# A change to a kernel

A Trainium2 kernel in raw Bass. Each change is traced through the code before it is run; then its result is given, and at the end why.

## The inputs

From the reference program:

~~~python
kernel_name = 'mk_seq_postln_d1_jaxref_r4_98ecc4'
~~~

The reference program's inputs, by name, type and shape:

~~~text
L0_attn_hidden: float32 [8, 512, 512]
L0_attn_time_decay: float32 [512]
L0_attn_time_first: float32 [512]
L0_attn_time_mix_key: float32 [1, 1, 512]
L0_attn_time_mix_value: float32 [1, 1, 512]
L0_attn_time_mix_receptance: float32 [1, 1, 512]
L0_attn_Wk: float32 [512, 512]
L0_attn_Wv: float32 [512, 512]
L0_attn_Wr: float32 [512, 512]
L0_attn_Wo: float32 [512, 512]
L0_ffn_router_w: float32 [8, 512]
L0_ffn_down_w: float32 [8, 16, 512]
L0_ffn_up_w: float32 [8, 512, 16]
~~~

## The kernel

This version passes the check below. Parts that the changes do not touch are left out, as marked.

~~~python
import math
from contextlib import ExitStack
import concourse.bass as bass
from concourse import mybir
F32 = mybir.dt.float32
F32R = mybir.dt.float32r
ALU = mybir.AluOpType
ACT = mybir.ActivationFunctionType
AX = mybir.AxisListType
NB, T, H = 8, 512, 512
C = H // 128
NT = T // 128
E, I = 8, 16
EI = E * I
HD = EI + E
U = NB * C
LAST = NB - 1
NEG = -1e38
EPS = 1e-5
NKT = 4
NRW = 8
CLIP = 22.0
E_CLIP = math.exp(-CLIP)
TABLES = "natural_log_exp_and_others"
def rwkv_moe_postln(nc, x, xt, vec, wk, wv, wr, wo, dr, up, tri, out):
    with ExitStack() as ctx:
        def sb(name, shape, dt=F32):
            return ctx.enter_context(nc.sbuf_tensor(name, shape, dt))
        def bank(name):
            return ctx.enter_context(nc.psum_tensor(name, [128, 512], F32))
        def sem(name):
            return ctx.enter_context(nc.semaphore(name))
        WKH, WKL = sb("WKH", [128, C, H], F32R), sb("WKL", [128, C, H], F32R)
        WVH, WVL = sb("WVH", [128, C, H], F32R), sb("WVL", [128, C, H], F32R)
        WRH, WRL = sb("WRH", [128, C, H], F32R), sb("WRL", [128, C, H], F32R)
        WO = sb("WO", [128, C, H])
        DR = sb("DR", [128, C, HD])
        UP = sb("UP", [128, H])
        IDN = sb("IDN", [128, 128])
        TRI = sb("TRI", [128, E * E])
        VEC = sb("VEC", [128, 5, C])
        CST = sb("CST", [128, 4, C])
        XT = sb("XT", [128, C, T + 1])
        XN = [sb(f"XN{i}", [128, NT, H]) for i in range(2)]
        D = sb("D", [128, C, T])
        KT = [sb(f"KT{i}", [128, T]) for i in range(NKT)]
        KH, KL = sb("KH", [128, C, T], F32R), sb("KL", [128, C, T], F32R)
        VH, VL = sb("VH", [128, C, T], F32R), sb("VL", [128, C, T], F32R)
        RH, RL = sb("RH", [128, C, T], F32R), sb("RL", [128, C, T], F32R)
        M = sb("M", [128, T + 1])
        EX = [sb(f"EX{i}", [128, 2, T]) for i in range(2)]
        NUM, DEN = sb("NUM", [128, T + 1]), sb("DEN", [128, T + 1])
        NU, DQ = sb("NU", [128, T]), sb("DQ", [128, T])
        SCR = sb("SCR", [128, C, T])
        RW = [sb(f"RW{i}", [128, T]) for i in range(NRW)]
        X1T = sb("X1T", [128, C, T])
        HS = [sb(f"HS{i}", [128, NT, HD]) for i in range(2)]
        AGT = sb("AGT", [128, T])
        GS = sb("GS", [128, 3, NT * E])
        GM = sb("GM", [128, 3, NT])
        SUM1, SQ1, LV1, RS1, NM1 = (sb(n + "1", [128, 3 * NT]) for n in ("SUM", "SQ", "LV", "RS", "NM"))
        ST, MV = sb("ST", [128, 5, 6]), sb("MV", [128, 5, 2])
        SUM2, SQ2, LV2, RS2, NM2 = (sb(n + "2", [128, 3 * NT]) for n in ("SUM", "SQ", "LV", "RS", "NM"))
        PK = [bank("PK0"), bank("PK1")]
        PV, PR = bank("PV"), bank("PR")
        PP, PH, PT, PU = bank("PP"), bank("PH"), bank("PT"), bank("PU")
        TD, NTD, CC, QB = (CST[:, i, :] for i in range(4))
        JUNK = SCR[:, 3, :]
        def full(b, which, c):
            if b == 0:
                early = [AGT[:, :], UP[:, :]] + [h[:, :, :].rearrange("p n h -> p (n h)")[:, 0:T] for h in HS]
                return (SCR[:, c, :], RW[C + c][:, :], early[c])[which]
            if which == 2:
                return D[:, c, :]
            return KT[(C * (2 * (b - 1) + which) + c) % NKT][:, :]
        def xn_at(t):
            b, n = divmod(t, NT)
            return XT[:, n, 1:T + 1] if b == LAST else XN[b % 2][:, n, :]
        def col(t):
            b, n = divmod(t, NT)
            i = NT * (2 if b == LAST else b % 2) + n
            return slice(i, i + 1)
        STEPS = [(b, 0, NT) for b in range(LAST)] + [(LAST, 0, NT // 2), (LAST, NT // 2, NT)]
        spare = EX[1][:, :, :].rearrange("p a t -> p (a t)")
        def step_of(t):
            b, n = divmod(t, NT)
            return b + (b == LAST and n >= NT // 2)
        class Part:
            def __init__(self, k):
# ... lines 90 to 98 left out
                self.hs = hs[:, lo:hi, :]
                self.gs = [gs[:, i, E * lo:E * hi] for i in range(3)]
                self.gm = [gm[:, i, lo:hi] for i in range(3)]
                self.agt = (DQ if tail else AGT)[:, 128 * lo:128 * hi]
                self.turned_at = ((PK[0], PH)[lo // 2] if tail else PU)[:, 0:128 * (hi - lo)]
            def tiled(self, a):
                return a.rearrange("p (n h) -> p n h", n=self.n)
        PARTS = [Part(k) for k in range(len(STEPS))]
        def tail_bank(t, *banks):
            return banks[t % NT][:, :]
        def projected_at(t):
            return tail_bank(t, PP, PT, PK[0], PH) if t // NT == LAST else PP[:, :]
        def turned_at(t):
            return tail_bank(t, PK[1], PV, PK[1], PV) if t // NT == LAST else PT[:, :]
        def x1t_at(t):
            b, n = divmod(t, NT)
            if b == LAST:
                return D[:, :, 128 * n:128 * n + 128]
            return X1T[:, 2 + t % 2, :].rearrange("p (c t) -> p c t", c=C)
        def hidden_at(t):
            return ((PR, PP)[t % 2] if t // NT == LAST else PH)[:, 0:HD]
        def up_at(t):
            return tail_bank(t, PT, PU, PK[1], PV) if t // NT == LAST else PU[:, :]
        MEASURED = [NT * (LAST - 2) + 3, NT * (LAST - 1) + 1, NT * (LAST - 1) + 3, NT * LAST + 1, NT * LAST + 3]
        def squared(t):
            return t + 1 - sum(m <= t for m in MEASURED)
        def hs_at(t):
            p = PARTS[step_of(t)]
            return p.hs[:, t - p.tiles[0], :]
        def sems(names):
            return {n: sem("s_" + n) for n in names.split()}
        q = sems("vec ws00 ws01 ws02 ws10 ws11 ws12 ws20 ws21 ws22 wo dr up tri out0 out1 out2 out3 xt0 xt1 xt2 xt3 xn0 xn1 xn2 xn3 xm0 xm1 xm2 xm3 "
                 "cm idn etd td cc hw lwk lw z0 d0 "
                 "d kt hi lo k v r kc vc rc m w rl eb ea eq den p num bb c e rr t g ln f rw "
                 "wo_ res sq1 lv1 rs1 nm1 nrp tr x1t h hc gx gm gd gr gs gw gt ge gq ga gk gg "
                 "sa se sl sg sh agd agt agc up_ res2 st2 mv2 sq2 lv2 rs2 nm2 nrm2")
        block = ctx.enter_context(nc.Block())
        SLOTS = range(U)
        def tiles_of(s):
            if s < C:
                return []
            if s < C * LAST:
                return [s - C]
            return list(range(NT * (LAST - 1), NT * LAST))[2 * (s - C * LAST):2 * (s - C * LAST) + 2]
        def batch(b):
            return 0 <= b < NB
        def gated(s):
            if s == U - 1:
                return LAST - 1
            return s // C - 2 if s % C == 1 and batch(s // C - 2) else None
        @block.sync
        def _(eng):
            def load_xt(b, c):
                if b:
                    eng.wait_ge(q["kt"], 3 * C * (b - 1) + 2 * C + c + 1)
                eng.dma_start(XT[:, c, 1:T + 1], xt[b, 128 * c:128 * c + 128, :]).then_inc(q[f"xt{c}"], 16)
            def load_xn(b, n):
                if b == LAST:
                    eng.wait_ge(q["kt"], 3 * C * NB)
                    eng.dma_start(XT[:, n, 1:T + 1], x[b, 128 * n:128 * n + 128, :]).then_inc(q[f"xt{n}"], 16)
                    return
                if b >= 2:
                    eng.wait_ge(q[f"out{n}"], 16 * (b - 1))
                eng.dma_start(XN[b % 2][:, n, :], x[b, 128 * n:128 * n + 128, :])\
                   .then_inc(q[f"x{'nm'[b % 2]}{n}"], 16)
            def store(b, n):
                eng.wait_ge(q["nrm2"], NT * b + n + 1)
                eng.dma_start(out[b, 128 * n:128 * n + 128, :], xn_at(NT * b + n)).then_inc(q[f"out{n}"], 16)
            def load_w(dst, src, s, lo=0, hi=H):
                eng.dma_start(dst[:, :, lo:hi], src.rearrange("(c p) n -> p c n", p=128)[:, :, lo:hi])\
                   .then_inc(q[s], 16)
            eng.dma_start(VEC[:, :, :], vec).then_inc(q["vec"], 16)
            for c in range(C):
                load_xt(0, c)
            for i, (lo, hi) in enumerate(((0, 128), (128, 256), (256, H))):
                load_w(X1T, wk, f"ws0{i}", lo, hi)
                load_w(XN[0], wv, f"ws1{i}", lo, hi)
                load_w(XN[1], wr, f"ws2{i}", lo, hi)
            for c in range(C):
                load_xt(1, c)
            load_w(WO, wo, "wo")
            load_w(DR, dr, "dr", 0, HD)
            eng.dma_start(TRI[:, :], tri).then_inc(q["tri"], 16)
            for i in range(2):
                eng.wait_ge(q["lw"], i + 1)
                eng.wait_ge(q["vr"[i]], C)
                for n in range(NT):
                    load_xn(i, n)
            eng.dma_start(UP[:, :], up).then_inc(q["up"], 16)
            for c in range(C):
                load_xt(2, c)
            for b in range(1, LAST):
                for n in range(2 if b >= 2 else 0):
                    store(b - 2, n)
                for n in range(2 if b >= 2 else 0):
                    load_xn(b, n)
                for c in range(C):
                    if b + 2 <= LAST:
                        load_xt(b + 2, c)
                    elif b == LAST - 1:
                        load_xn(LAST, c)
                for n in range(2, NT if b >= 2 else 0):
                    store(b - 2, n)
                for n in range(2, NT if b >= 2 else 0):
                    load_xn(b, n)
            for b in range(LAST - 2, NB):
                for n in range(NT):
                    store(b, n)
            for n in range(NT):
                eng.wait_ge(q[f"out{n}"], 16 * NB)
        @block.tensor
        def _(eng):
            def whole(dst, stage, u, which):
                o = slice(128 * u, 128 * u + 128)
                eng.wait_ge(q[f"ws{which}{min(u, 2)}"], 16)
                for c in range(C):
                    if u == 0:
                        eng.wait_ge(q["kt"], C * which + c + 1)
                    last = eng.matmul(dst[:, :], stage[:, c, o], full(0, which, c), start=(c == 0), stop=(c == C - 1))
                return last
# ... lines 219 to 237 left out
            def key(u):
                if u >= 2:
                    eng.wait_ge(q["num"], u - 1)
                last = split(PK[u % 2], (WKH, WKL), KH, KL, u, 0, "kc") if u >= C else whole(PK[u % 2], X1T, u, 0)
                last.then_inc(q["k"], 1)
            def value(u):
                eng.wait_ge(q["c"], u)
                last = split(PV, (WVH, WVL), VH, VL, u, 1, "vc") if u >= C else whole(PV, XN[0], u, 1)
                last.then_inc(q["v"], 1)
            def rec(u):
                eng.wait_ge(q["rw"], u)
                last = split(PR, (WRH, WRL), RH, RL, u, 2, "rc") if u >= C else whole(PR, XN[1], u, 2)
                last.then_inc(q["r"], 1)
            def projected(t, chunks):
                b, n = divmod(t, NT)
                for c in chunks:
                    last = eng.matmul(projected_at(t), RW[(C * b + c) % NRW][:, 128 * n:128 * n + 128], WO[:, c, :],
                                      start=(c == 0), stop=(c == C - 1))
                return last
            def project(t):
                b, n = divmod(t, NT)
                if n == 0:
                    eng.wait_ge(q["rw"], C * (b + 1))
                if t == 0:
                    eng.wait_ge(q["wo"], 16)
                else:
                    eng.wait_ge(q["res"], t)
                projected(t, range(C)).then_inc(q["wo_"], 1)
            def project_most(t):
                n = t % NT
                eng.wait_ge(q["rw"], U - 1)
                if n == 0:
                    eng.wait_ge(q["res"], NT * LAST)
                elif n == 1:
                    eng.wait_ge(q["x1t"], NT * LAST)
                elif n == 2:
                    eng.wait_ge(q["num"], U - 1)
                else:
                    eng.wait_ge(q["hc"], NT * LAST)
                projected(t, range(C - 1))
            def project_rest(t):
                eng.wait_ge(q["rw"], U)
                projected(t, range(C - 1, C)).then_inc(q["wo_"], 1)
            def turn(t):
                b, n = divmod(t, NT)
                if t == 0:
                    eng.wait_ge(q["idn"], 1)
                elif b < LAST:
                    eng.wait_ge(q["x1t"], t)
                elif n == 0:
                    eng.wait_ge(q["num"], U)
                elif n == 1:
                    eng.wait_ge(q["c"], U)
                else:
                    eng.wait_ge(q["x1t"], t - 1)
                eng.wait_ge(q["nrp"], t + 1)
                for c in range(C):
                    last = eng.transpose(turned_at(t)[:, 128 * c:128 * c + 128],
                                         xn_at(t)[:, 128 * c:128 * c + 128], IDN[:, :])
                last.then_inc(q["tr"], 1)
            def hidden(t):
                b, n = divmod(t, NT)
                if t == 0:
                    eng.wait_ge(q["dr"], 16)
                if b == LAST and n == 0:
                    eng.wait_ge(q["rw"], U)
                elif b == LAST and n == 1:
                    eng.wait_ge(q["res"], NT * LAST + 1)
                elif b == LAST:
                    eng.wait_ge(q["hc"], t - 1)
                elif t:
                    eng.wait_ge(q["hc"], t)
                eng.wait_ge(q["x1t"], t + 1)
                for c in range(C):
                    last = eng.matmul(hidden_at(t), x1t_at(t)[:, c, :], DR[:, c, :],
                                      start=(c == 0), stop=(c == C - 1))
                last.then_inc(q["h"], 1)
            def ffn_turn(k):
                p = PARTS[k]
                eng.wait_ge(q["agd"], k + 1)
                if p.b == LAST:
                    eng.wait_ge(q["res"], NT * LAST + 3 + k - LAST)
                else:
                    eng.wait_ge(q["res2"], NT * k)
                for n in range(p.n):
                    o = slice(128 * n, 128 * n + 128)
                    last = eng.transpose(p.turned_at[:, o], p.s2[:, o], IDN[:, :])
                last.then_inc(q["agt"], 1)
            def ffn_up(t):
                b, n = divmod(t, NT)
                k = step_of(t)
                o = 128 * (t - PARTS[k].tiles[0])
                if t == 0:
                    eng.wait_ge(q["up"], 16)
                eng.wait_ge(q["agc"], k + 1)
                if b == LAST and n == 0:
                    eng.wait_ge(q["res"], t + 2)
                elif b == LAST and n >= 2:
                    eng.wait_ge(q["x1t"], t + 1)
                else:
                    eng.wait_ge(q["res2"], t)
                eng.matmul(up_at(t), PARTS[k].agt[:, o:o + 128], UP[:, :],
                           start=True, stop=True).then_inc(q["up_"], 1)
            eng.wait_ge(q["z0"], 1)
            for _ in range(5):
                eng.matmul(PP[:, :], RW[0][:, 0:128], RW[0][:, :], start=True, stop=True)
            key(0)
            key(1)
            value(0)
            for s in SLOTS:
                b, j = divmod(s, C)
                t2, t3 = NT * (b - 2), NT * (b - 3)
# ... lines 350 to 352 left out
                if j == 3 and s < U - 1 and batch(b - 2):
                    ffn_up(t2 + 1)
                if j == 0 and batch(b - 3):
                    ffn_up(t3 + 3)
                if j == 0:
                    for t in now[:1]:
# ... lines 359 to 380 left out
                if j == 2 and s < U - 2 and batch(b - 2):
                    ffn_up(t2)
            t5, t6, t7 = (NT * (LAST - i) for i in (2, 1, 0))
            project_most(t7)
            hidden(t6 + 3)
            project_most(t7 + 1)
            ffn_up(t5)
            project_most(t7 + 2)
            project_most(t7 + 3)
            for n in range(NT):
                project_rest(t7 + n)
            ffn_up(t5 + 1)
            turn(t7)
            ffn_up(t5 + 2)
            turn(t7 + 1)
            hidden(t7)
            turn(t7 + 2)
            hidden(t7 + 1)
            turn(t7 + 3)
            ffn_up(t5 + 3)
            hidden(t7 + 2)
            hidden(t7 + 3)
            ffn_turn(LAST - 1)
            for n in range(NT):
                ffn_up(t6 + n)
            ffn_turn(LAST)
            ffn_up(t7)
            ffn_up(t7 + 1)
            ffn_turn(LAST + 1)
            ffn_up(t7 + 2)
            ffn_up(t7 + 3)
        @block.scalar
        def _(eng):
            eng.preload_act_table_set(TABLES)
            def act(s, *a, **k):
                eng.activation(*a, **k).then_inc(q[s], 1)
            def decay_gates(u):
                j, w, ex = u % C, PK[u % 2], EX[u % 2]
                eng.wait_ge(q["w"], u + 1)
                if u >= 2:
                    eng.wait_ge(q["num"], u - 1)
                    eng.wait_ge(q["bb"], u - 1)
                    eng.wait_ge(q["e"], u - 1)
                if u == 0:
                    eng.wait_ge(q["cc"], 2)
                act("rl", ex[:, 0, :], w[:, :], ACT.Relu, scale=-1.0)
                act("rl", ex[:, 1, :], w[:, :], ACT.Relu, bias=QB[:, j:j + 1], scale=-1.0)
                act("rl", w[:, :], w[:, :], ACT.Relu)
            def decay_exps(u):
                w, ex = PK[u % 2], EX[u % 2]
                eng.wait_ge(q["rl"], 3 * u + 1)
                act("eb", ex[:, 0, :], ex[:, 0, :], ACT.Exp, scale=-1.0)
                eng.wait_ge(q["rl"], 3 * u + 3)
                act("ea", w[:, :], w[:, :], ACT.Exp, scale=-1.0)
                act("eq", ex[:, 1, :], ex[:, 1, :], ACT.Exp, bias=CLIP, scale=-1.0)
            def receptance(u):
                eng.wait_ge(q["r"], u + 1)
                act("rr", PR[:, :], PR[:, :], ACT.Relu, bias=CLIP)
                eng.wait_ge(q["rr"], u + 1)
                act("t", PR[:, :], PR[:, :], ACT.Exp, scale=-1.0)
            def log_g(u):
                eng.wait_ge(q["g"], u + 1)
                act("ln", PR[:, :], PR[:, :], ACT.Ln, scale=math.exp(CLIP))
            def factor(u):
                eng.wait_ge(q["ln"], u + 1)
                act("f", PR[:, :], PR[:, :], ACT.Exp, scale=-1.0)
            def highs(b, which, chunks=range(C)):
                high, done, freed = ((KH, "k", "kc"), (VH, "v", "vc"), (RH, "r", "rc"))[which]
                for c in chunks:
                    eng.wait_ge(q["kt"], C * (3 * b + which) + c + 1)
                    if b > 1 and c < C - 1:
                        eng.wait_ge(q[freed], (C - 1) * (b - 2) + c + 1)
                    elif b > 1:
                        eng.wait_ge(q[done], C * b)
                    act("hi", high[:, c, :], full(b, which, c), ACT.Copy)
            def spread(t):
                eng.wait_ge(q["res"], t + 1)
                act("sq1", JUNK, xn_at(t), ACT.Square, bias=SUM1[:, col(t)], scale=-float(H),
                    accum_out=SQ1[:, col(t)])
                eng.wait_ge(q["sq1"], t + 1)
                act("lv1", LV1[:, col(t)], SQ1[:, col(t)], ACT.Ln, bias=EPS, scale=float(H) ** -3)
                eng.wait_ge(q["lv1"], t + 1)
                act("rs1", RS1[:, col(t)], LV1[:, col(t)], ACT.Exp, scale=-0.5)
            def spread2(t):
                if t in MEASURED:
                    i = MEASURED.index(t)
                    eng.wait_ge(q["mv2"], i + 1)
                    act("lv2", LV2[:, col(t)], MV[:, i, 1:2], ACT.Ln, bias=EPS)
                else:
                    eng.wait_ge(q["res2"], t + 1)
                    act("sq2", JUNK, xn_at(t), ACT.Square, bias=SUM2[:, col(t)], scale=-float(H),
                        accum_out=SQ2[:, col(t)])
                    eng.wait_ge(q["sq2"], squared(t))
                    act("lv2", LV2[:, col(t)], SQ2[:, col(t)], ACT.Ln, bias=EPS, scale=float(H) ** -3)
                eng.wait_ge(q["lv2"], t + 1)
                act("rs2", RS2[:, col(t)], LV2[:, col(t)], ACT.Exp, scale=-0.5)
            def turned(t):
                eng.wait_ge(q["tr"], t + 1)
                if t == NT * LAST:
                    eng.wait_ge(q["lo"], 3 * C * LAST)
                elif 2 <= t < NT * LAST:
                    eng.wait_ge(q["h"], t - 1)
                act("x1t", x1t_at(t), turned_at(t).rearrange("p (c t) -> p c t", c=C), ACT.Copy)
            def hidden_copy(t):
                eng.wait_ge(q["h"], t + 1)
                act("hc", hs_at(t), hidden_at(t), ACT.Copy)
            def ffn_in(k):
                p = PARTS[k]
                eng.wait_ge(q["hc"], p.tiles[-1] + 1)
                eng.wait_ge(q["agd"], min(k, LAST))
                act("sa", p.tiled(p.s1), p.hs[:, :, 0:EI], ACT.Relu, bias=CLIP)
                eng.wait_ge(q["gd"], k + 1)
                act("gx", p.gs[0], p.gs[0], ACT.Exp)
                eng.wait_ge(q["sa"], k + 1)
                act("se", p.s1, p.s1, ACT.Exp, scale=-1.0)
                eng.wait_ge(q["se"], k + 1)
                act("sl", p.s1, p.s1, ACT.Ln, bias=1.0, scale=math.exp(CLIP))
                eng.wait_ge(q["sl"], k + 1)
                act("sg", p.s1, p.s1, ACT.Exp, scale=-1.0)
            def ffn_out(k):
                p = PARTS[k]
                eng.wait_ge(q["agt"], k + 1)
                eng.wait_ge(q["up_"], NT * min(k, LAST - 1))
                act("agc", p.agt, p.turned_at, ACT.Copy)
            eng.wait_ge(q["vec"], 16)
            act("etd", NTD, VEC[:, 0, :], ACT.Exp)
            def high_weights(i):
                stage, high = ((X1T, WKH), (XN[0], WVH), (XN[1], WRH))[i]
                for n in range(3):
                    eng.wait_ge(q[f"ws{i}{n}"], 16)
                act("hw", high[:, :, :], stage[:, :, :], ACT.Copy)
# ... lines 512 to 514 left out
            for s in SLOTS:
# ... lines 516 to 546 left out
                for t in past[1:]:
                    turned(t)
                if s < U - 1:
                    decay_exps(s + 1)
# ... lines 551 to 554 left out
                if j == 0 and batch(b - 3):
                    spread2(t3 + 3)
                if j == 3 and s < U - 1 and batch(b - 2):
                    spread2(t2 + 1)
                for t in now[:1]:
                    spread(t)
                if s == 3:
                    highs(1, 2)
                for t in past[1:] if s < U - 2 else []:
                    hidden_copy(t)
            t5, t6, t7 = (NT * (LAST - i) for i in (2, 1, 0))
            ffn_in(LAST - 1)
            spread2(t5)
            spread(t7)
            spread(t7 + 1)
            spread2(t5 + 1)
            spread(t7 + 2)
            turned(t7)
            spread(t7 + 3)
            turned(t7 + 1)
            hidden_copy(t7)
            turned(t7 + 2)
            hidden_copy(t7 + 1)
            turned(t7 + 3)
            ffn_in(LAST)
            hidden_copy(t7 + 2)
            hidden_copy(t7 + 3)
            ffn_out(LAST - 1)
            spread2(t5 + 2)
            ffn_in(LAST + 1)
            spread2(t5 + 3)
            spread2(t6)
            ffn_out(LAST)
            spread2(t6 + 1)
            spread2(t6 + 2)
            ffn_out(LAST + 1)
            spread2(t6 + 3)
            for n in range(NT):
                spread2(t7 + n)
        @block.vector
        def _(eng):
            def scan_max(u):
                j = u % C
                eng.wait_ge(q["k"], u + 1)
                eng.wait_ge(q["w"], u)
                eng.tensor_tensor_scan(M[:, 1:T + 1], TD[:, j:j + 1].to_broadcast([128, T]), PK[u % 2][:, :], NEG,
                                       ALU.add, ALU.max).then_inc(q["m"], 1)
            def lead(u):
                j, pk = u % C, PK[u % 2]
                eng.wait_ge(q["m"], u + 1)
                eng.scalar_tensor_tensor(out=pk[:, :], in0=pk[:, :], scalar=NTD[:, j:j + 1],
                                         in1=M[:, 0:T], op0=ALU.add, op1=ALU.subtract).then_inc(q["w"], 1)
            def scan_den(u):
                eng.wait_ge(q["eb"], u + 1)
                eng.wait_ge(q["ea"], u + 1)
                eng.wait_ge(q["e"], u)
                eng.tensor_tensor_scan(DEN[:, 1:T + 1], PK[u % 2][:, :], EX[u % 2][:, 0, :], 0.0, ALU.mult, ALU.add)\
                   .then_inc(q["den"], 1)
            def value_kept(u):
                b = EX[u % 2][:, 0, :]
                eng.wait_ge(q["v"], u + 1)
                eng.wait_ge(q["den"], u + 1)
                eng.tensor_tensor(b, b, PV[:, :], ALU.mult).then_inc(q["p"], 1)
            def value_now(u):
                eng.wait_ge(q["eq"], u + 1)
                eng.wait_ge(q["p"], u + 1)
                eng.tensor_tensor(PV[:, :], EX[u % 2][:, 1, :], PV[:, :], ALU.mult).then_inc(q["bb"], 1)
            def scan_num(u):
                eng.wait_ge(q["p"], u + 1)
                eng.wait_ge(q["c"], u)
                eng.tensor_tensor_scan(NUM[:, 1:T + 1], PK[u % 2][:, :], EX[u % 2][:, 0, :], 0.0, ALU.mult, ALU.add)\
                   .then_inc(q["num"], 1)
            def numerator(u):
                eng.wait_ge(q["num"], u + 1)
                eng.wait_ge(q["bb"], u + 1)
                eng.wait_ge(q["rw"], u)
                eng.tensor_tensor(NU[:, :], NUM[:, 0:T], PV[:, :], ALU.add).then_inc(q["c"], 1)
            def gate(u):
                eng.wait_ge(q["e"], u + 1)
                eng.wait_ge(q["t"], u + 1)
                eng.scalar_tensor_tensor(out=PR[:, :], in0=PR[:, :], scalar=E_CLIP, in1=DQ[:, :],
                                         op0=ALU.add, op1=ALU.mult).then_inc(q["g"], 1)
            def weigh(u):
                eng.wait_ge(q["f"], u + 1)
                eng.wait_ge(q["c"], u + 1)
                if u >= NRW:
                    eng.wait_ge(q["wo_"], NT * ((u - NRW) // C + 1))
                eng.tensor_tensor(RW[u % NRW][:, :], NU[:, :], PR[:, :], ALU.mult).then_inc(q["rw"], 1)
            def mix(b, which, c):
                if b:
                    eng.wait_ge(q["d"], C // 2 + C * (b - 1) + c + 1)
                else:
                    eng.wait_ge(q["d0" if c % 2 else "d"], c // 2 + 1)
                if b and which < 2:
                    i = C * (2 * (b - 1) + which) + c
                    if i >= NKT:
                        eng.wait_ge(q["lo"], C * (3 * ((i - NKT) // (2 * C))) + (i - NKT) % (2 * C) + 1)
                eng.scalar_tensor_tensor(out=full(b, which, c), in0=D[:, c, :], scalar=VEC[:, 2 + which, c:c + 1],
                                         in1=XT[:, c, 0:T], op0=ALU.mult, op1=ALU.add).then_inc(q["kt"], 1)
            def mixes(b, which, *chunks):
                if batch(b):
                    for c in chunks:
                        mix(b, which, c)
            def residual(t):
                b, n = divmod(t, NT)
                if b == LAST:
                    eng.wait_ge(q[f"xt{n}"], 16 * (NB + 1))
                else:
                    eng.wait_ge(q[f"x{'nm'[b % 2]}{n}"], 16 * (b // 2 + 1))
                eng.wait_ge(q["wo_"], t + 1)
                eng.scalar_tensor_tensor(out=xn_at(t), in0=projected_at(t), scalar=1.0, in1=xn_at(t), op0=ALU.mult,
                                         op1=ALU.add, accum_out=SUM1[:, col(t)]).then_inc(q["res"], 1)
            def residual2(t):
                eng.wait_ge(q["up_"], t + 1)
                eng.scalar_tensor_tensor(out=xn_at(t), in0=up_at(t), scalar=1.0, in1=xn_at(t), op0=ALU.mult,
                                         op1=ALU.add, accum_out=SUM2[:, col(t)]).then_inc(q["res2"], 1)
            def moments2(t):
                i = MEASURED.index(t)
                eng.wait_ge(q["res2"], t + 1)
                eng.bn_stats(ST[:, i, :], xn_at(t)).then_inc(q["st2"], 1)
                eng.wait_ge(q["st2"], i + 1)
                eng.bn_aggr(MV[:, i, :], ST[:, i, :]).then_inc(q["mv2"], 1)
            def over(a, n):
                return a.unsqueeze(2).to_broadcast([128, n, E])
            def gate_scores(k):
                p = PARTS[k]
                eng.wait_ge(q["hc"], p.tiles[-1] + 1)
                eng.tensor_reduce(p.gm[0], p.hs[:, :, EI:HD], AX.X, ALU.max).then_inc(q["gm"], 1)
                eng.wait_ge(q["gm"], k + 1)
                eng.tensor_tensor(p.tiled(p.gs[0]), p.hs[:, :, EI:HD], over(p.gm[0], p.n), ALU.subtract)\
                   .then_inc(q["gd"], 1)
            def gate_top(k):
                p = PARTS[k]
                def pick(i):
                    return p.hs[:, :, EI:HD].unsqueeze(i).to_broadcast([128, p.n, E, E])
                gt, eq = (g.rearrange("p (n e f) -> p n e f", n=p.n, e=E) for g in (p.gt, p.eq))
                tri = TRI[:, :].rearrange("p (e f) -> p e f", e=E).unsqueeze(1).to_broadcast([128, p.n, E, E])
                if k == 0:
                    eng.wait_ge(q["tri"], 16)
                eng.wait_ge(q["agt"], min(k, LAST))
                eng.tensor_tensor(eq, pick(2), pick(3), ALU.is_equal).then_inc(q["ge"], 1)
                eng.tensor_tensor(gt, pick(2), pick(3), ALU.is_gt).then_inc(q["gt"], 1)
                eng.wait_ge(q["ge"], k + 1)
                eng.tensor_tensor(eq, eq, tri, ALU.mult).then_inc(q["gq"], 1)
                eng.wait_ge(q["gx"], k + 1)
                eng.tensor_reduce(p.gm[1], p.tiled(p.gs[0]), AX.X, ALU.add).then_inc(q["gs"], 1)
                eng.wait_ge(q["gq"], k + 1)
                eng.wait_ge(q["gt"], k + 1)
                eng.tensor_tensor(p.gt, p.gt, p.eq, ALU.add).then_inc(q["ga"], 1)
                eng.wait_ge(q["gs"], k + 1)
                eng.reciprocal(p.gm[2], p.gm[1]).then_inc(q["gr"], 1)
                eng.wait_ge(q["ga"], k + 1)
                eng.tensor_reduce(p.tiled(p.gs[2]), gt, AX.X, ALU.add).then_inc(q["gk"], 1)
                eng.wait_ge(q["gr"], k + 1)
                eng.tensor_tensor(p.tiled(p.gs[1]), p.tiled(p.gs[0]), over(p.gm[2], p.n), ALU.mult)\
                   .then_inc(q["gw"], 1)
                eng.wait_ge(q["gw"], k + 1)
                eng.wait_ge(q["gk"], k + 1)
                eng.scalar_tensor_tensor(out=p.gs[2], in0=p.gs[2], scalar=2.0, in1=p.gs[1],
                                         op0=ALU.is_lt, op1=ALU.mult).then_inc(q["gg"], 1)
            def silu(k):
                p = PARTS[k]
                eng.wait_ge(q["sg"], k + 1)
                eng.tensor_tensor(p.tiled(p.s1), p.tiled(p.s1), p.hs[:, :, 0:EI], ALU.mult).then_inc(q["sh"], 1)
                eng.wait_ge(q["sh"], k + 1)
                eng.wait_ge(q["gg"], k + 1)
                a, o = (s.rearrange("p (n i) -> p n i", i=I) for s in (p.s1, p.s2))
                eng.tensor_tensor(o, a, p.gs[2].unsqueeze(2).to_broadcast([128, p.n * E, I]), ALU.mult)\
                   .then_inc(q["agd"], 1)
# ... lines 724 to 728 left out
            eng.wait_ge(q["etd"], 1)
            eng.tensor_scalar(TD, NTD, -1.0, None, ALU.mult).then_inc(q["td"], 1)
            eng.wait_ge(q["td"], 1)
            eng.tensor_tensor(CC, TD, VEC[:, 1, :], ALU.add).then_inc(q["cc"], 1)
            eng.wait_ge(q["cc"], 1)
            eng.tensor_scalar(QB, CC, -1.0, CLIP, ALU.mult, ALU.add).then_inc(q["cc"], 1)
            def difference(c):
                eng.wait_ge(q[f"xt{c}"], 16)
                if c == 1:
                    eng.wait_ge(q["cm"], 1)
                eng.tensor_tensor(D[:, c, :], XT[:, c, 1:T + 1], XT[:, c, 0:T], ALU.subtract).then_inc(q["d0"], 1)
            def low_weights():
                eng.wait_ge(q["hw"], 1)
                eng.tensor_tensor(WKL[:, :, :], X1T[:, :, :], WKH[:, :, :].bitcast(F32), ALU.subtract)\
                   .then_inc(q["lwk"], 1)
# ... lines 744 to 752 left out
            for s in SLOTS:
# ... lines 754 to 796 left out
                if j == 2:
                    mixes(b + 1, 1, *((3,) if b else (2, 3)))
                    if s < U - 2 and batch(b - 2):
                        residual2(t2)
                if j == 3:
                    mixes(b + 1, 2, 3)
                    if s < U - 1 and batch(b - 2):
                        residual2(t2 + 2)
                if k is not None and s < U - 1:
                    silu(k)
                if s < U - 2 and gated(s + 1) is not None:
                    gate_scores(gated(s + 1))
            t5, t6, t7 = (NT * (LAST - i) for i in (2, 1, 0))
            residual2(t5)
            gate_top(LAST - 1)
            silu(LAST - 1)
            residual(t7)
            residual(t7 + 1)
            residual(t7 + 2)
            residual(t7 + 3)
            residual2(t5 + 1)
            residual2(t5 + 2)
            residual2(t5 + 3)
            gate_scores(LAST)
            moments2(t5 + 3)
            gate_top(LAST)
            gate_scores(LAST + 1)
            residual2(t6)
            silu(LAST)
            residual2(t6 + 1)
            gate_top(LAST + 1)
            moments2(t6 + 1)
            residual2(t6 + 2)
            silu(LAST + 1)
            residual2(t6 + 3)
            moments2(t6 + 3)
            residual2(t7)
            residual2(t7 + 1)
            moments2(t7 + 1)
            residual2(t7 + 2)
            residual2(t7 + 3)
            moments2(t7 + 3)
        @block.gpsimd
        def _(eng):
            def difference(b, c):
                if b == 0 and c == 0:
                    eng.wait_ge(q["cm"], 1)
                eng.wait_ge(q[f"xt{c}"], 16 * (b + 1))
                if b >= 2:
                    eng.wait_ge(q["lo"], 3 * C * (b - 2) + 2 * C + c + 1)
                eng.tensor_tensor(D[:, c, :], XT[:, c, 1:T + 1], XT[:, c, 0:T], ALU.subtract).then_inc(q["d"], 1)
            def lows(b, which, chunks=range(C)):
                hi, lo = ((KH, KL), (VH, VL), (RH, RL))[which]
                for c in chunks:
                    eng.wait_ge(q["hi"], C * (3 * (b - 1) + which) + c + 1)
                    eng.tensor_tensor(lo[:, c, :], full(b, which, c), hi[:, c, :].bitcast(F32), ALU.subtract)\
                       .then_inc(q["lo"], 1)
            def denominator(u):
                eng.wait_ge(q["den"], u + 1)
                eng.wait_ge(q["eq"], u + 1)
                eng.wait_ge(q["g"], u)
                eng.tensor_tensor(DQ[:, :], DEN[:, 0:T], EX[u % 2][:, 1, :], ALU.add).then_inc(q["e"], 1)
            def normalise(t):
                eng.wait_ge(q["rs1"], t + 1)
                eng.tensor_scalar(NM1[:, col(t)], SUM1[:, col(t)], RS1[:, col(t)], -1.0 / H, ALU.mult, ALU.mult)\
                   .then_inc(q["nm1"], 1)
                eng.wait_ge(q["nm1"], t + 1)
                eng.tensor_scalar(xn_at(t), xn_at(t), RS1[:, col(t)], NM1[:, col(t)], ALU.mult, ALU.add)\
                   .then_inc(q["nrp"], 1)
            def normalise2(t):
                i = MEASURED.index(t) if t in MEASURED else None
                total, scale = (SUM2[:, col(t)], -1.0 / H) if i is None else (MV[:, i, 0:1], -1.0)
                eng.wait_ge(q["rs2"], t + 1)
                eng.tensor_scalar(NM2[:, col(t)], total, RS2[:, col(t)], scale, ALU.mult, ALU.mult)\
                   .then_inc(q["nm2"], 1)
                eng.wait_ge(q["nm2"], t + 1)
                eng.tensor_scalar(xn_at(t), xn_at(t), RS2[:, col(t)], NM2[:, col(t)], ALU.mult, ALU.add)\
                   .then_inc(q["nrm2"], 1)
            eng.memset(XT[:, :, 0:1], 0.0).then_inc(q["cm"], 1)
# ... lines 876 to 881 left out
            def low_weights(i):
                stage, high, low = ((X1T, WKH, WKL), (XN[0], WVH, WVL), (XN[1], WRH, WRL))[i]
                eng.wait_ge(q["hw"], i + 1)
                eng.tensor_tensor(low[:, :, :], stage[:, :, :], high[:, :, :].bitcast(F32), ALU.subtract)\
                   .then_inc(q["lw"], 1)
            for s in SLOTS:
# ... lines 888 to 898 left out
                if j == 0 and batch(b - 3):
                    normalise2(t3 + 2)
                    normalise2(t3 + 3)
                if j == 2 and batch(b + 1):
                    lows(b + 1, 0)
                if s == 2:
                    low_weights(2)
                if j == 3 and batch(b + 1):
                    lows(b + 1, 1)
                if j == 3 and batch(b - 2):
                    if s < U - 1:
                        normalise2(t2)
                        normalise2(t2 + 1)
                if j == 3 and batch(b + 1):
                    lows(b + 1, 2)
                for t in now[:1]:
                    normalise(t)
            t5, t6, t7 = (NT * (LAST - i) for i in (2, 1, 0))
            normalise2(t5)
            normalise(t7)
            normalise(t7 + 1)
            normalise2(t5 + 1)
            normalise(t7 + 2)
            normalise(t7 + 3)
            normalise2(t5 + 2)
            normalise2(t5 + 3)
            for n in range(NT):
                normalise2(t6 + n)
            for n in range(NT):
                normalise2(t7 + n)
def kernel(L0_attn_hidden, L0_attn_time_decay, L0_attn_time_first, L0_attn_time_mix_key,
           L0_attn_time_mix_value, L0_attn_time_mix_receptance, L0_attn_Wk, L0_attn_Wv, L0_attn_Wr,
           L0_attn_Wo, L0_ffn_router_w, L0_ffn_down_w, L0_ffn_up_w):
    import numpy as np
    import concourse.bacc as bacc
    from concourse.bass_utils import run_bass_kernel_spmd
    x = np.ascontiguousarray(L0_attn_hidden)
    rows = [np.asarray(a).reshape(C, 128) for a in
            (L0_attn_time_decay, L0_attn_time_first, L0_attn_time_mix_key, L0_attn_time_mix_value,
             L0_attn_time_mix_receptance)]
    down = np.asarray(L0_ffn_down_w).reshape(EI, H)
    arrays = {
        "x": x,
        "xt": np.ascontiguousarray(x.transpose(0, 2, 1)),
        "vec": np.ascontiguousarray(np.stack(rows).transpose(2, 0, 1)),
        "wk": np.ascontiguousarray(L0_attn_Wk),
        "wv": np.ascontiguousarray(L0_attn_Wv),
        "wr": np.ascontiguousarray(L0_attn_Wr),
        "wo": np.ascontiguousarray(L0_attn_Wo),
        "dr": np.ascontiguousarray(np.concatenate([down, np.asarray(L0_ffn_router_w)]).T),
        "up": np.ascontiguousarray(np.asarray(L0_ffn_up_w).transpose(0, 2, 1).reshape(EI, H)),
        "tri": np.broadcast_to(np.tril(np.ones((E, E), np.float32), -1).reshape(1, E * E), (128, E * E)).copy(),
    }
    nc = bacc.Bacc("TRN2", target_bir_lowering=False, num_devices=1)
    args = [nc.dram_tensor("in_" + n, a.shape, mybir.dt.from_np(a.dtype), kind="ExternalInput").ap()
            for n, a in arrays.items()]
    out = nc.dram_tensor("out_0", (NB, T, H), F32, kind="ExternalOutput").ap()
    rwkv_moe_postln(nc, *args, out)
    r = run_bass_kernel_spmd(nc, [{"in_" + n: a for n, a in arrays.items()}], core_ids=[0])
    return r.results[0]["out_0"]
~~~

## The check

Each version is built for the chip and then run in the instruction-level simulator with its race detector on. The run must end, and the outputs must be finite and agree with the reference within bounds. A version can fail by a data race, a semaphore race, a deadlock, NaN or inf, wrong values, a read of memory that it has not written, or a refusal by the build. The simulator fills memory that was never written with NaN and refuses most reads of bytes that still belong to an earlier tile. The race detector takes semaphore waits and drains, with what follows from them, as order. Queue order serves between TensorE's matmuls and transposes, except in the row-tile case below; on another engine it does not order a compute instruction's write after an earlier compute instruction's read, whatever the distance. It also counts as data races, when nothing orders them, two engines on one PSUM bank and 32-partition quadrant, reads included; two matmuls from different row tiles of one tiling mode into one bank and quadrant; and two Pool instructions in which different Q7 cores both read or both write the same 16 partitions, the cores being counted from each operand's start partition. A wait on an engine's compute instruction covers its earlier compute instructions. Most reads of SBUF or PSUM bytes last written under another tensor's name are refused, padding included.

## Change 1, to the kernel above

~~~diff
--- before.py
+++ after.py
@@ -59,7 +59,7 @@
         GS = sb("GS", [128, 3, NT * E])
         GM = sb("GM", [128, 3, NT])
         SUM1, SQ1, LV1, RS1, NM1 = (sb(n + "1", [128, 3 * NT]) for n in ("SUM", "SQ", "LV", "RS", "NM"))
-        ST, MV = sb("ST", [128, 5, 6]), sb("MV", [128, 5, 2])
+        ST, MV = sb("ST", [128, 7, 6]), sb("MV", [128, 7, 2])
         SUM2, SQ2, LV2, RS2, NM2 = (sb(n + "2", [128, 3 * NT]) for n in ("SUM", "SQ", "LV", "RS", "NM"))
         PK = [bank("PK0"), bank("PK1")]
         PV, PR = bank("PV"), bank("PR")
@@ -118,10 +118,13 @@
         def hidden_at(t):
             return ((PR, PP)[t % 2] if t // NT == LAST else PH)[:, 0:HD]
         def up_at(t):
-            return tail_bank(t, PT, PU, PK[1], PV) if t // NT == LAST else PU[:, :]
+            if t // NT == LAST:
+                return tail_bank(t, PT, PU, PK[1], PV)
+            return tail_bank(t, PU, PR, PP, PU) if t // NT == LAST - 1 else PU[:, :]
         MEASURED = [NT * (LAST - 2) + 3, NT * (LAST - 1) + 1, NT * (LAST - 1) + 3, NT * LAST + 1, NT * LAST + 3]
-        def squared(t):
-            return t + 1 - sum(m <= t for m in MEASURED)
+        MEASURED1 = [NT * LAST + 1, NT * LAST + 3]
+        def squared(t, measured):
+            return t + 1 - sum(m <= t for m in measured)
         def hs_at(t):
             p = PARTS[step_of(t)]
             return p.hs[:, t - p.tiles[0], :]
@@ -130,7 +133,7 @@
         q = sems("vec ws00 ws01 ws02 ws10 ws11 ws12 ws20 ws21 ws22 wo dr up tri out0 out1 out2 out3 xt0 xt1 xt2 xt3 xn0 xn1 xn2 xn3 xm0 xm1 xm2 xm3 "
                  "cm idn etd td cc hw lwk lw z0 d0 "
                  "d kt hi lo k v r kc vc rc m w rl eb ea eq den p num bb c e rr t g ln f rw "
-                 "wo_ res sq1 lv1 rs1 nm1 nrp tr x1t h hc gx gm gd gr gs gw gt ge gq ga gk gg "
+                 "wo_ res st1 mv1 sq1 lv1 rs1 nm1 nrp tr x1t h hc gx gm gd gr gs gw gt ge gq ga gk gg "
                  "sa se sl sg sh agd agt agc up_ res2 st2 mv2 sq2 lv2 rs2 nm2 nrm2")
         block = ctx.enter_context(nc.Block())
         SLOTS = range(U)
@@ -334,6 +337,10 @@
                     eng.wait_ge(q["res"], t + 2)
                 elif b == LAST and n >= 2:
                     eng.wait_ge(q["x1t"], t + 1)
+                elif b == LAST - 1 and 0 < n < NT - 1:
+                    eng.wait_ge(q["hc"], NT * LAST + 2 + n)
+                elif b == LAST - 1 and n:
+                    eng.wait_ge(q["res2"], t - 2)
                 else:
                     eng.wait_ge(q["res2"], t)
                 eng.matmul(up_at(t), PARTS[k].agt[:, o:o + 128], UP[:, :],
@@ -390,25 +397,23 @@
             for n in range(NT):
                 project_rest(t7 + n)
             ffn_up(t5 + 1)
-            turn(t7)
-            ffn_up(t5 + 2)
-            turn(t7 + 1)
+            for n in range(2):
+                turn(t7 + n)
             hidden(t7)
             turn(t7 + 2)
             hidden(t7 + 1)
             turn(t7 + 3)
-            ffn_up(t5 + 3)
+            ffn_up(t5 + 2)
             hidden(t7 + 2)
             hidden(t7 + 3)
+            ffn_up(t5 + 3)
             ffn_turn(LAST - 1)
-            for n in range(NT):
-                ffn_up(t6 + n)
             ffn_turn(LAST)
-            ffn_up(t7)
-            ffn_up(t7 + 1)
+            for t in range(t6, t7):
+                ffn_up(t)
             ffn_turn(LAST + 1)
-            ffn_up(t7 + 2)
-            ffn_up(t7 + 3)
+            for t in range(t7, NT * NB):
+                ffn_up(t)
         @block.scalar
         def _(eng):
             eng.preload_act_table_set(TABLES)
@@ -454,11 +459,16 @@
                         eng.wait_ge(q[done], C * b)
                     act("hi", high[:, c, :], full(b, which, c), ACT.Copy)
             def spread(t):
-                eng.wait_ge(q["res"], t + 1)
-                act("sq1", JUNK, xn_at(t), ACT.Square, bias=SUM1[:, col(t)], scale=-float(H),
-                    accum_out=SQ1[:, col(t)])
-                eng.wait_ge(q["sq1"], t + 1)
-                act("lv1", LV1[:, col(t)], SQ1[:, col(t)], ACT.Ln, bias=EPS, scale=float(H) ** -3)
+                if t in MEASURED1:
+                    i = MEASURED1.index(t)
+                    eng.wait_ge(q["mv1"], i + 1)
+                    act("lv1", LV1[:, col(t)], MV[:, 5 + i, 1:2], ACT.Ln, bias=EPS)
+                else:
+                    eng.wait_ge(q["res"], t + 1)
+                    act("sq1", JUNK, xn_at(t), ACT.Square, bias=SUM1[:, col(t)], scale=-float(H),
+                        accum_out=SQ1[:, col(t)])
+                    eng.wait_ge(q["sq1"], squared(t, MEASURED1))
+                    act("lv1", LV1[:, col(t)], SQ1[:, col(t)], ACT.Ln, bias=EPS, scale=float(H) ** -3)
                 eng.wait_ge(q["lv1"], t + 1)
                 act("rs1", RS1[:, col(t)], LV1[:, col(t)], ACT.Exp, scale=-0.5)
             def spread2(t):
@@ -470,7 +480,7 @@
                     eng.wait_ge(q["res2"], t + 1)
                     act("sq2", JUNK, xn_at(t), ACT.Square, bias=SUM2[:, col(t)], scale=-float(H),
                         accum_out=SQ2[:, col(t)])
-                    eng.wait_ge(q["sq2"], squared(t))
+                    eng.wait_ge(q["sq2"], squared(t, MEASURED))
                     act("lv2", LV2[:, col(t)], SQ2[:, col(t)], ACT.Ln, bias=EPS, scale=float(H) ** -3)
                 eng.wait_ge(q["lv2"], t + 1)
                 act("rs2", RS2[:, col(t)], LV2[:, col(t)], ACT.Exp, scale=-0.5)
@@ -565,13 +575,10 @@
             t5, t6, t7 = (NT * (LAST - i) for i in (2, 1, 0))
             ffn_in(LAST - 1)
             spread2(t5)
-            spread(t7)
-            spread(t7 + 1)
-            spread2(t5 + 1)
-            spread(t7 + 2)
-            turned(t7)
-            spread(t7 + 3)
-            turned(t7 + 1)
+            for n in range(NT):
+                spread(t7 + n)
+            for n in range(2):
+                turned(t7 + n)
             hidden_copy(t7)
             turned(t7 + 2)
             hidden_copy(t7 + 1)
@@ -579,15 +586,16 @@
             ffn_in(LAST)
             hidden_copy(t7 + 2)
             hidden_copy(t7 + 3)
+            spread2(t5 + 1)
+            ffn_in(LAST + 1)
             ffn_out(LAST - 1)
             spread2(t5 + 2)
-            ffn_in(LAST + 1)
+            ffn_out(LAST)
             spread2(t5 + 3)
             spread2(t6)
-            ffn_out(LAST)
             spread2(t6 + 1)
+            ffn_out(LAST + 1)
             spread2(t6 + 2)
-            ffn_out(LAST + 1)
             spread2(t6 + 3)
             for n in range(NT):
                 spread2(t7 + n)
@@ -668,6 +676,12 @@
                 eng.wait_ge(q["up_"], t + 1)
                 eng.scalar_tensor_tensor(out=xn_at(t), in0=up_at(t), scalar=1.0, in1=xn_at(t), op0=ALU.mult,
                                          op1=ALU.add, accum_out=SUM2[:, col(t)]).then_inc(q["res2"], 1)
+            def moments(t):
+                i = MEASURED1.index(t)
+                eng.wait_ge(q["res"], t + 1)
+                eng.bn_stats(ST[:, 5 + i, :], xn_at(t)).then_inc(q["st1"], 1)
+                eng.wait_ge(q["st1"], i + 1)
+                eng.bn_aggr(MV[:, 5 + i, :], ST[:, 5 + i, :]).then_inc(q["mv1"], 1)
             def moments2(t):
                 i = MEASURED.index(t)
                 eng.wait_ge(q["res2"], t + 1)
@@ -691,7 +705,8 @@
                 tri = TRI[:, :].rearrange("p (e f) -> p e f", e=E).unsqueeze(1).to_broadcast([128, p.n, E, E])
                 if k == 0:
                     eng.wait_ge(q["tri"], 16)
-                eng.wait_ge(q["agt"], min(k, LAST))
+                if k < LAST:
+                    eng.wait_ge(q["agt"], k)
                 eng.tensor_tensor(eq, pick(2), pick(3), ALU.is_equal).then_inc(q["ge"], 1)
                 eng.tensor_tensor(gt, pick(2), pick(3), ALU.is_gt).then_inc(q["gt"], 1)
                 eng.wait_ge(q["ge"], k + 1)
@@ -812,22 +827,24 @@
             silu(LAST - 1)
             residual(t7)
             residual(t7 + 1)
+            moments(t7 + 1)
             residual(t7 + 2)
             residual(t7 + 3)
+            moments(t7 + 3)
             residual2(t5 + 1)
+            gate_scores(LAST)
+            gate_top(LAST)
             residual2(t5 + 2)
+            gate_scores(LAST + 1)
+            silu(LAST)
+            gate_top(LAST + 1)
             residual2(t5 + 3)
-            gate_scores(LAST)
+            residual2(t6)
+            silu(LAST + 1)
             moments2(t5 + 3)
-            gate_top(LAST)
-            gate_scores(LAST + 1)
-            residual2(t6)
-            silu(LAST)
             residual2(t6 + 1)
-            gate_top(LAST + 1)
             moments2(t6 + 1)
             residual2(t6 + 2)
-            silu(LAST + 1)
             residual2(t6 + 3)
             moments2(t6 + 3)
             residual2(t7)
@@ -857,8 +874,10 @@
                 eng.wait_ge(q["g"], u)
                 eng.tensor_tensor(DQ[:, :], DEN[:, 0:T], EX[u % 2][:, 1, :], ALU.add).then_inc(q["e"], 1)
             def normalise(t):
+                i = MEASURED1.index(t) if t in MEASURED1 else None
+                total, scale = (SUM1[:, col(t)], -1.0 / H) if i is None else (MV[:, 5 + i, 0:1], -1.0)
                 eng.wait_ge(q["rs1"], t + 1)
-                eng.tensor_scalar(NM1[:, col(t)], SUM1[:, col(t)], RS1[:, col(t)], -1.0 / H, ALU.mult, ALU.mult)\
+                eng.tensor_scalar(NM1[:, col(t)], total, RS1[:, col(t)], scale, ALU.mult, ALU.mult)\
                    .then_inc(q["nm1"], 1)
                 eng.wait_ge(q["nm1"], t + 1)
                 eng.tensor_scalar(xn_at(t), xn_at(t), RS1[:, col(t)], NM1[:, col(t)], ALU.mult, ALU.add)\
@@ -915,17 +934,10 @@
                     normalise(t)
             t5, t6, t7 = (NT * (LAST - i) for i in (2, 1, 0))
             normalise2(t5)
-            normalise(t7)
-            normalise(t7 + 1)
-            normalise2(t5 + 1)
-            normalise(t7 + 2)
-            normalise(t7 + 3)
-            normalise2(t5 + 2)
-            normalise2(t5 + 3)
             for n in range(NT):
-                normalise2(t6 + n)
-            for n in range(NT):
-                normalise2(t7 + n)
+                normalise(t7 + n)
+            for t in range(t5 + 1, NT * NB):
+                normalise2(t)
 def kernel(L0_attn_hidden, L0_attn_time_decay, L0_attn_time_first, L0_attn_time_mix_key,
            L0_attn_time_mix_value, L0_attn_time_mix_receptance, L0_attn_Wk, L0_attn_Wv, L0_attn_Wr,
            L0_attn_Wo, L0_ffn_router_w, L0_ffn_down_w, L0_ffn_up_w):
~~~

### Trace

1. The diff, in order:
 - ST and MV grow from 5 to 7 rows.
 - `up_at` spreads tiles 24..27 over PU, PR, PP, PU. `MEASURED1` = [29, 31], and `squared` gets a list argument.
 - Semaphores st1 and mv1 are added.
 - `ffn_up` gets new waits for b = 6.
 - The TensorE tail is reordered: ffn_up(22), ffn_up(23), and ffn_turn(7) before ffn_up(24).
 - `spread` takes MV rows 5 and 6 for tiles 29 and 31; `spread2` only passes the list.
 - The ScalarE tail is reordered: ffn_in(8) comes before ffn_out(6).
 - `moments` is new.
 - `gate_top` loses its agt wait for k = 7, 8.
 - The VectorE tail is reordered.
 - `normalise` reads MV for 29 and 31, and the Pool tail is reordered.

2. Space. Floats per partition before the change: six weights 12288, WO 2048, DR 544, UP 512, IDN/TRI/VEC/CST 228, XT 2052, XN 4096, D 2048, KT 2048, six K/V/R tensors 12288, M 513, EX 2048, NUM and DEN 1026, NU and DQ 1024, SCR 2048, RW 4096, X1T 2048, HS 1088, AGT 512, GS and GM 108, ten statistics 120, ST and MV 40. The sum is 52823, or 211292 bytes. The change adds 16 floats, giving 211356. The Trainium skill's SBUF page puts usable space near 208 KiB = 212992 bytes. Rounding odd sizes up to 32 bytes adds a few hundred bytes and still fits. The semaphore list comes to 110 names, under the 256 on the core, of which some are reserved.

3. New PSUM banks. ffn_up(24) writes PU after `res2` >= 24, so residual2(23) has read PU, and after agc >= 7, so ffn_out(6) has read the turned data there. ffn_up(25) writes PR after hc >= 28+2+1 = 31: hidden_copy(30), the last reader of PR (`(PR, PP)[t % 2]`), is done. ffn_up(26) writes PP after hc >= 32, which is hidden_copy(31). ffn_up(27) writes PU after res2 >= 25, which is residual2(24). Do these waits match the banks exactly? They do, one by one.

4. The next users of the banks. ffn_up(28) uses PT after res >= 30, residual(29) being PT's reader. ffn_up(29) uses PU after res2 >= 29, which covers residual2(27). ffn_up(30) and ffn_up(31) use PK[1] and PV after x1t >= 31 and 32. ffn_turn(7) uses PK[0] after res >= 31, and ffn_turn(8) uses PH after res >= 32. No bank is shared by two engines without order.

5. Can the tail deadlock? VectorE residual2(20) and silu(6) lead to the residuals of 28..31, with mv1 in between. Pool and ScalarE serve tiles 28..31 with no res2 need past spread2(20). TensorE ffn_up(21) needs res2 >= 21, which holds. Turns and hiddens 28, 29 follow, so hc reaches 30. VectorE residual2(21) needs up_ >= 22, then gate_scores(7) needs hc >= 30. ScalarE ffn_in(7) needs gd >= 8, which is given, and raises gx to 8 for gate_top(7). ffn_up(22) needs res2 >= 22, already set by residual2(21).

6. Continuing: hidden(30) and hidden(31) need hc 29 and 30, and hc then reaches 32 after ffn_in(7). gate_scores(8) gives gd 9; ScalarE passes spread2(21) and runs ffn_in(8), with agd >= 7 and gd >= 9. silu(7) and gate_top(8) proceed. ffn_up(23) meets res2 >= 23; residual2(23) sets res2 to 24; ffn_turn(6) and ffn_turn(7) then run, since agd is 8. ffn_out(6) has agt >= 7 and up_ >= 24. ffn_up(24) feeds residual2(24), and silu(8) follows with sg 9.

7. The end: spread2(23) waits mv2 >= 1 from moments2(23), which follows silu(8). spread2(25) needs residual2(25), fed by ffn_up(25), which needs no ScalarE work beyond hc. ffn_up(27) needs res2 >= 25. ffn_turn(8) has agd 9. ffn_out(8) follows spread2(25), with no cycle. ffn_up(28) needs only agc >= 8 and res >= 30; ffn_up(30) needs agc >= 9 from ffn_out(8). Pool's order 21..31 matches the order of rs2, and the final stores match nrm2. The queues drain.

8. The removed wait. `eng.wait_ge(q["agt"], min(k, LAST))` held gate_top(7), and through it silu(7), behind ffn_turn(6), which reads part 6's s2. Now silu(7) runs before ffn_turn(6). Does s2 of part 7 or 8, or their gt/eq, share bytes with s2 of part 6? The assignments are in the partly left out `__init__`. Printed evidence: `spare` is 1024 floats of EX[1], and two tail parts need 2 x (256 + 256) = 1024 for s1 and s2. Tail parts also get their own `agt` (DQ) and own turned banks. This points to disjoint storage but does not prove it; no printed line shows an overlap.

9. What else came with that wait? It also implied that silu(6) had completed before gate_top(7) writes. moments(29) waits `st1` >= 1 on a bn_stats issued after silu(6), and a wait covers earlier instructions of that engine. So reads of gs, s1 and hs by silu(6) are over before gate_scores(7). The gk write into gs[2] also follows gx >= 8, behind agd >= 7 on ScalarE.

10. ffn_in(8) now precedes ffn_out(6), so its write of s1(8) loses the agt >= 7 order. The same storage question arises. ffn_in(7) wrote s1(7) with only agd >= 7 before too, and `spare` would hold both. If they lie in EX[1], its last users (value_now(31), denominator(31), scan_num(31)) are complete: gate(31) waits e, numerator(31) waits num and bb, and agd >= 7 follows these on VectorE.

11. hidden_copy(28) no longer follows spread2(21). Could it overwrite hs still being read? ffn_in(6) waits agd >= 6, and spread(28) waits res >= 29, a VectorE instruction after silu(6). Every earlier hs reader is covered.

12. Moments. bn_stats reads 512 floats of XT[:, 1, 1:513] or XT[:, 3, 1:513] after res >= 30 or 32, and bn_aggr writes MV row 5 or 6 after st1 >= 1 or 2. ScalarE reads MV after mv1; Pool reads MV and overwrites the tile after rs1, which follows lv1 and mv1. For sq1, tile 28 waits 29 and tile 30 waits 31 - 1 = 30, exactly the increments made. The shift is -1.0 x mean x rs, equal to -SUM/H x rs, and the variance needs no H^-3. moments2 keeps the order 23, 25, 27, 29, 31, so `mv2` counts match.

13. Other buffers: AGT is rewritten by ffn_out(6) after up_ >= 24, so ffn_up(23) has read it. DQ is rewritten long after gate(31). JUNK is written only by ScalarE, with each sq1 or sq2 awaited.

14. Weighing: banks, counts and the queue walk all close. The riskiest new access is silu(7)'s write of tail s2 beside ffn_turn(6)'s read of part 6's s2. No printed line closes it fully; that `spare` and the tail's s1 and s2 are of equal size is a hint of disjointness, no more. If that were wrong, the likely failure would be wrong values. The forecast is a pass.

Verdict before the run: it passes the check (chance of passing: 85 in 100).

### Result

The version passed the check.

## Why change 1 passed

A near version failed with a data race:

~~~text
PsumBankConflict: PSUM bank conflict (core 0): DVE READ(PP) and the earlier PE WRITE(PP) both use PSUM bank 4, partitions 0-31, and nothing orders them: the earlier instruction is PE instruction #1503 and engine DVE is only synchronized with PE instructions through #1502.
Prior Instruction I-2299 :  PE Matmult wait:S[s_hc]>=32 out=[dt.float32@PP_set:[[512, 128], [1, 512]]] in=[dt.float32@UP_set:[[512, 128], [1, 512]], dt.float32@AGT_set+256:[[512, 128], [1, 128]]] start_tensor_calc=True stop_tensor_calc=True tile_size=(128, 128) tile_position=(0, 0)  update:S[s_up_]++1
[cut]
~~~

From that version to this one:

~~~diff
--- before.py
+++ after.py
@@ -409,14 +409,10 @@
             ffn_up(t5 + 3)
             ffn_turn(LAST - 1)
-            ffn_up(t6)
             ffn_turn(LAST)
-            ffn_up(t6 + 1)
-            ffn_up(t7)
-            ffn_up(t6 + 2)
+            for t in range(t6, t7):
+                ffn_up(t)
             ffn_turn(LAST + 1)
-            ffn_up(t6 + 3)
-            ffn_up(t7 + 1)
-            ffn_up(t7 + 2)
-            ffn_up(t7 + 3)
+            for t in range(t7, NT * NB):
+                ffn_up(t)
         @block.scalar
         def _(eng):
~~~

`residual2(t)` waits only for a count, `eng.wait_ge(q["up_"], t + 1)`. That names tile t's matmul only if TensorE issues `ffn_up` in tile order. A miscount is dangerous; here tiles 24 to 27 use PU, PR, PP, PU. This version keeps the order with `for t in range(t6, t7):`, then `ffn_turn(LAST + 1)`, then `for t in range(t7, NT * NB):`. So `ffn_up(26)` makes the 27th increment, the one `residual2(26)` waits for.

The near version issued `ffn_up(t6 + 1)`, `ffn_up(t7)`, `ffn_up(t6 + 2)`. There `ffn_up(28)` made increment 27 and `ffn_up(26)` increment 28. `residual2(26)` could pass at 27 and read PP while `ffn_up(26)` was still unordered.

The message fits: PE #1503 waits `S[s_hc]>=32`, writes PP and reads `AGT_set+256`, which is tile 26 (28+2+2 = 32, offset 128*2 = 256). DVE was synchronized only through #1502. The DVE instruction is not printed; it is likely `residual2(26)`.

The counting rule comes from the code. The bank rule comes from the message, and the Trainium skill's PSUM page agrees.

The other new bank users have their own waits: hc >= 31 for PR, hc >= 32 for PP, and res2 >= 25 for PU's second use.

On a chip. No chip run of this version is shown, and a pass in the simulator leaves that open.

The trace in hindsight. The forecast was right. Steps 3 to 7 carried it: the waits on reused banks and the queue walk hold on recount. The count of `up_` against issue order, the place where the near version broke, was never stated; such a count or order is checked for rs2 and nrm2, in step 7, and for sq1 and `mv2`, in step 12. Step 7 also says that ffn_up(25) needs no ScalarE work beyond hc. It waits for agc >= 7 as well, which ScalarE raises in ffn_out(6); ffn_up(24) has already waited for that count, so the walk still closes.

Step 13 is false: "JUNK is written only by ScalarE". JUNK is `SCR[:, 3, :]`, and `full(0, 0, 3)` is the same bytes, written by VectorE in `mix` for batch 0.

Steps 8 and 10 rested on the left-out `__init__` and a guess about `spare`. The pass shows that the detector found no race there; it does not show the layout.

To carry over. When a change reorders producers that share one counting semaphore, check that the n-th increment still comes from the tile whose consumer waits for n, above all where the tiles now lie in different PSUM banks.
